# A change to a kernel

A Trainium2 kernel in raw Bass. Each change is traced through the code before it is run; then its result is given, and at the end why.

## The kernel

This version passes the check below. Parts that the changes do not touch are left out, as marked.

~~~python
import concourse.bass as bass
from concourse import mybir
from contextlib import ExitStack
P = 128
D = 128
HID = 256
HALF = 64
BLK = 4
GROUP = P * BLK
CHUNKS = (12, 5, 2)
MAX_MAIN = CHUNKS[0]
OVER = 8
RING = 4
EPS = 1e-5
ALPHA = 0.2
REC = 4
# ... lines 17 to 21 left out
AX = mybir.AxisListType
def slot(group, ring):
    return group[1] % ring
def turn(group, ring):
    t, k = group
    return t * (RING // ring) + k // ring
def number(group):
    return group[0] * RING + group[1]
def before(group):
    return (group[1] - 2) % RING, group[0] + (group[1] - 2) // RING + 1
def static(group):
    return isinstance(group[0], int)
def very_first(group):
    return static(group) and number(group) == 0
def ahead(group, n):
    return (group[0], group[1] + n)
class Shape:
    def __init__(self, nodes, edges):
        self.nodes, self.edges = nodes, edges
# ... lines 41 to 48 left out
        self.table = self.groups + RING + 2
        cuts = [c for c in (RING * (self.groups // 96), RING * (self.groups * 20 // 256)) if c >= 2 * RING]
        cuts = [0] + cuts + [self.groups]
        self.spans = [(a, b, m) for a, b, m in zip(cuts, cuts[1:], CHUNKS[-len(cuts) + 1:])]
def gnn_kernel(nc, x, src, dst, edge_weight, W1l, b1l, W1r, W2cat, b2l, C1, c1, C2, c2, gamma, beta,
# ... lines 54 to 62 left out
    with ExitStack() as ctx:
        def sb(name, shape, dt=F32):
            return ctx.enter_context(nc.sbuf_tensor(name, shape, dt))
        k = {}
        k["table"] = sb("group_table", [1, s.table * REC], I32)
        k["base"] = sb("group_base", [P, s.table])
        k["iota"] = sb("node_of_column", [P, GROUP])
        k["ident"] = sb("identity", [P, P])
# ... lines 71 to 75 left out
        k["W2"] = sb("W2_s", [P, 2, 2 * D])
# ... lines 77 to 79 left out
        k["C2"] = sb("C2_s", [HALF + 1, D])
# ... lines 81 to 91 left out
        for kind, x_of, rows, to, projected in (
                ("sage1", x, x, y_dram, p_dram), ("sage2", y_dram, p_dram, x1_dram, None),
                ("contrast", x1_dram, x1_dram, x2_dram, None), ("basis", x2_dram, x2_dram, x3_dram, None),
                ("weighted", x3_dram, x3_dram, out, None)):
            for span in s.spans:
                node_pass(nc, s, k, kind, span, records, x_of, rows, to, projected)
def setup(nc, s, k, src, dst, edge_weight, W1l, b1l, W1r, W2cat, b2l, C1, c1, C2, c2, gamma, beta,
          bases, comp, root, bias, V1, v1, V2, v2, records):
    E, J, T = s.edges, s.per_part, s.table
    with ExitStack() as ctx:
        def sb(name, shape, dt=F32):
            return ctx.enter_context(nc.sbuf_tensor(name, shape, dt))
        def sem(name):
            return ctx.enter_context(nc.semaphore("setup_" + name))
# ... lines 106 to 109 left out
        dst_f = sb("dst_f", [P, J])
        next_f = sb("next_f", [P, J])
        rec = sb("rec", [P, J, REC], I32)
# ... lines 113 to 119 stand in the diff
        w_acc = sb("w_acc", [P, 2, D])
        bound = sb("bound", [1, T + 1])
# ... lines 122 to 125 left out
        rounds_f = sb("rounds_f", [1, T + 1])
        zero_f = sb("zero_f", [1, T + 1])
        prefix_f = sb("prefix_f", [1, T + 1])
        sums = ctx.enter_context(nc.psum_tensor("bound_sums", [1, 512], F32))
# ... lines 130 to 132 left out
        cleared = sem("cleared")
        iotas = sem("iotas")
        step = sem("vector_step")
# ... lines 136 to 181 left out
        def _(dve):
# ... lines 183 to 187 left out
            dve.tensor_copy(k["base"][:, :], base_i[:, :])
# ... lines 189 to 191 left out
            dve.tensor_copy(next_f[:, :], next_i[:, :]).then_inc(step, 1)
            dve.wait_ge(step, 3)
# ... lines 194 to 207 stand in the diff
            def link(ins):
                nonlocal n
                n += 1
                ins.then_inc(step, 1)
# ... lines 212 to 230 left out
            for a, b, _ in s.spans:
                link(dve.tensor_tensor_scan(prefix_f[:, a + 1:b], rounds_f[:, a + 1:b], zero_f[:, a + 1:b], 0.0, ALU.add, ALU.add))
            tab = k["table"][:, :].rearrange("a (g c) -> a g c", c=REC)
# ... lines 234 to 239 stand in the diff
                to = k["W"][:, :] if b == 7 else w_acc[:, b % 2, :]
                link(dve.scalar_tensor_tensor(to, bases_s[:, b, :], comp_s[:, b:b + 1], w_acc[:, (b - 1) % 2, :], ALU.mult, ALU.add))
        @block.tensor
        def _(pe):
            pe.wait_ge(counted, 1)
            pe.matmul(sums[:, 0:T + 1], ones[:, :], below[:, :], start=True, stop=True).then_inc(summed, 1)
def node_pass(nc, s, k, kind, span, records, x_dram, rows_dram, out_dram, p_dram):
    base_group, end_group, MAIN = span
    GROUPS = end_group - base_group
    LAG = {"sage1": 1, "sage2": 0, "contrast": 2, "basis": 1, "weighted": 1}[kind]
    KEEP = RING if kind == "contrast" else 2
    X_AHEAD = 3
    normed = kind != "sage2"
    node_major = kind in ("sage1", "sage2", "contrast")
    degree = kind == "sage1"
# ... lines 255 to 261 stand in the diff
        def pb(name, cols):
            return ctx.enter_context(nc.psum_tensor(f"{kind}{base_group}_{name}", [P, cols], F32))
        made = []
        def sem(name):
            made.append(nc.alloc_semaphore(f"{kind}{base_group}_{name}"))
            return made[-1]
        def sems(name, n):
            return [sem(f"{name}{i}") for i in range(n)]
        meta = sb("meta", [P, RING, MAIN, REC], I32)
# ... lines 271 to 277 stand in the diff
        st = sb("bn", [P, cols, 6])
        mv = sb("mean_var", [P, 2, cols, 2])
# ... lines 280 to 292 left out
        o_s = sb("out_tile", [P, 2, BLK, D])
        zero_s = sb("zero", [1, 1])
        tick_s = sb("tick", [1, 2])
# ... lines 296 to 302 stand in the diff
        st_o = sb("obn", [P, OVER, 6])
        mv_o = sb("omean_var", [P, OVER, 2])
# ... lines 305 to 307 left out
        if degree:
            deg = sb("deg", [P, BLK])
            invg = sb("inv_deg", [P, BLK])
            mean = sb("mean", [P, BLK, D])
            hT = sb("hT", [P, GROUP])
# ... lines 313 to 331 stand in the diff
            hc = sb("hiddenT", [HALF + 1, GROUP])
            e_s = sb("enhanced", [P, 2, BLK, D])
# ... lines 334 to 338 left out
            tr = pb("transposed", 512)
            hid = pb("hidden", 512)
            outp = pb("out", 512)
        if kind == "basis":
            aT = sb("aggT", [P, GROUP])
            hT = sb("hT", [P, GROUP])
            tr = pb("transposed", 512)
            outp = pb("out", 512)
        if kind == "weighted":
# ... lines 348 to 350 left out
            outp = pb("out", 512)
        meta_in = sems("meta_in", RING)
        x_in = sems("x_in", RING)
        raw_in = [sems(f"raw_in{c}_", RING) for c in range(MAIN)]
# ... lines 355 to 359 left out
        coef = sem("coef")
        relset = sem("rel")
        rows_ready = sems("rows_ready", RING)
        lo_ready = sems("lo_ready", RING)
        h_ready = sems("h_ready", RING)
        xb_ready = sems("xb_ready", RING)
        agg_done = sems("agg_done", RING)
        agg_free = sem("agg_free")
        out_ready = sems("out_ready", 2)
        stored = sems("stored", 2)
        cleared = sem("cleared")
# ... lines 371 to 383 left out
        o_lo = sem("olo_ready")
        o_agg = sem("oagg_done")
        if weighted:
            unweighted = sem("unweighted")
# ... lines 388 to 399 stand in the diff
                         "mv2_done", "coef2", "n_ready", "ng_ready", "o_var"],
            "basis": ["hT_psum", "hT_ready", "aT_ready", "out_psum"],
            "weighted": ["zT_ready", "hid_psum", "gT_ready", "out_psum"],
        }[kind]}
# ... lines 404 to 434 stand in the diff
                before = table(eng, group, 2, most * s.table)
                with eng.Fori(0, n) as i:
                    body(i, before + i)
        def rows_of(dram, g, n=GROUP):
            return dram[bass.ds(g * GROUP, n), :].rearrange("(p b) f -> p (b f)", b=BLK)
# ... lines 440 to 445 stand in the diff
                sp.wait_ge(seg[r], u)
                if weighted:
                    sp.wait_ge(lo_ready[r], u)
                    sp.wait_ge(rows_ready[r], u)
                first = table(sp, group, 0, s.edges)
# ... lines 451 to 453 left out
            def load_x(group, where, parts=P):
                r, u = slot(group, RING), turn(group, RING)
                if normed:
                    sp.wait_ge(xb_ready[r], u)
                    sp.wait_ge(h_ready[r], u)
                else:
                    sp.wait_ge(out_ready[slot(group, 2)], done(turn(group, 2) - 1))
# ... lines 461 to 466 stand in the diff
                elif g == s.tail_group and s.tail:
                    load_x(group, g, s.tail // BLK)
# ... lines 469 to 474 stand in the diff
                    first = table(sp, group, 0, s.edges)
                    before = table(sp, group, 2, s.table * most)
                    with sp.Fori(0, n) as i:
# ... lines 478 to 482 left out
                        at = first + MAIN * P + i * (OVER * P)
# ... lines 484 to 502 left out
            def step(group):
                overflow(group)
                load_x(ahead(group, X_AHEAD), node_group(ahead(group, X_AHEAD)))
                store_if(ahead(group, -LAG))
                load_meta(ahead(group, 5))
            def last(group):
                overflow(group)
                x_or_tail(ahead(group, X_AHEAD))
                store_if(ahead(group, -LAG))
                load_meta(ahead(group, 5))
# ... lines 513 to 521 left out
            for q in range(2):
                n = (full + 1 - q) // 2
# ... lines 524 to 534 stand in the diff
            pool.memset(zero_s[:, :], 0.0).then_inc(zeroed, 1)
            pool.memset(tick_s[:, 0:1], 0.0).then_inc(tick, 1)
# ... lines 537 to 546 stand in the diff
                pool.memset(exponents_o[:, :], -0.5)
                pool.memset(exponents[:, 0:cols], -0.5)
                pool.memset(exponents[:, cols:cols + BLK], 0.5)
                pool.memset(exponents[:, cols + BLK:powers], -0.5).then_inc(cleared, 1)
                pool.wait_ge(cleared, 2)
            def carry(n, sem_):
# ... lines 553 to 558 stand in the diff
                if not normed:
# ... lines 560 to 562 left out
                for c in range(MAIN):
                    pool.indirect_dma_start(raw[:, r, c, :], None, rows_dram,
# ... lines 565 to 570 stand in the diff
                b = k[bias_of[kind]][:, :]
# ... lines 572 to 587 left out
            def raise_powers(n):
# ... lines 589 to 597 stand in the diff
            def times_gamma(group):
                pool.wait_ge(dense["n_ready"], number(group) + 1)
                p = ahead(group, -1)
                pool.wait_ge(out_ready[slot(p, 2)], turn(p, 2) + 1)
                pool.tensor_tensor(ng_s[:, :, :], n_s[:, :, :], k["gamma"][:, :].unsqueeze(1).to_broadcast([P, BLK, D]),
                                   ALU.mult).then_inc(dense["ng_ready"], 1)
            def step(group):
                rounds_of(pool, group, overflow)
                gather(ahead(group, 4))
                if normed:
                    add_bias(ahead(group, 1))
                if kind == "contrast":
                    if not (static(group) and number(group) < 2):
                        times_gamma(ahead(group, -2))
                    raise_powers(ahead(group, 2))
# ... lines 613 to 620 left out
            if kind == "contrast":
                times_gamma(ahead(final_group, -1))
                raise_powers(ahead(final_group, 3))
                times_gamma(final_group)
# ... lines 625 to 630 stand in the diff
                dve.wait_ge(x_in[r], (turn(group, RING) + 1) * 16)
                if kind != "contrast":
                    dve.wait_ge(std_ready, done(g - 1))
# ... lines 634 to 642 left out
                if kind == "contrast":
                    dve.wait_ge(moments, g + 1)
                    dve.wait_ge(dense["pow_done"], done(g - 1))
                    ins = dve.tensor_scalar(pow_x[:, slot(group, 2), 0:cols], mv[:, slot(group, 2), :, 1], EPS, None, ALU.add)
# ... lines 647 to 652 stand in the diff
                dve.wait_ge(h_ready[slot(p, RING)], turn(p, RING) + 1)
                dve.wait_ge(rows_ready[slot(p, RING)], turn(p, RING) + 1)
# ... lines 655 to 661 left out
                dve.tensor_tensor(rel[:, q, :], mf[:, r, :, 1], k["base"][:, bass.ds(g + base_group, 1)].to_broadcast([P, MAIN]), ALU.subtract
                                  ).then_inc(relset, 1)
# ... lines 664 to 682 left out
            def overflow(group):
# ... lines 684 to 686 left out
                    dve.tensor_tensor(rel_o[:, :], mof[:, :, 1], k["base"][:, bass.ds(g, 1)].to_broadcast([P, OVER]), ALU.subtract
                                      ).then_inc(o_rel, 1)
                def body(i, o):
# ... lines 690 to 723 left out
                    of = msg_o[:, :, :] if normed else raw_o[:, :, :]
# ... lines 725 to 730 stand in the diff
                low_parts(group)
            def out_sum(group):
# ... lines 733 to 741 left out
                dve.tensor_tensor(o_s[:, q, :, :], term, xb[:, slot(group, RING), :, :], ALU.add).then_inc(out_ready[q], 1)
            def copy_hT(group, read):
                dve.wait_ge(dense["hT_psum"], number(group) + 1)
                dve.wait_ge(dense[read], number(group))
# ... lines 746 to 772 stand in the diff
                g, q = number(group), slot(group, 2)
                dve.wait_ge(dense["sq_done"], g + 1)
                dve.wait_ge(dense["pow_done"], g + 1)
                dve.tensor_reduce(pow_x[:, q, cols:cols + BLK], sq[:, :, :], AX.X, ALU.add).then_inc(dense["ssq_done"], 1)
# ... lines 777 to 808 left out
            def step(group):
                g, q, r = number(group), slot(group, 2), slot(group, RING)
                d = dense
                prev = None if very_first(group) else ahead(group, -1)
# ... lines 813 to 815 left out
                if kind == "sage1":
# ... lines 817 to 820 left out
                    if prev:
                        out_sum(prev)
# ... lines 823 to 833 stand in the diff
                    second = None if static(group) and number(group) < 2 else ahead(group, -2)
                    ln_coefficients(ahead(group, 1))
                    if second:
# ... lines 837 to 848 stand in the diff
                    if prev:
# ... lines 850 to 855 left out
                if kind == "weighted":
# ... lines 857 to 860 left out
                    dve.tensor_copy(zT[:, :], agg_of(group)).then_inc(d["zT_ready"], 1)
                    ln_coefficients(ahead(group, 2))
                    prepare(ahead(group, 1))
# ... lines 864 to 871 stand in the diff
            if normed:
# ... lines 873 to 885 left out
            if LAG:
                out_sum(final_group)
# ... lines 888 to 893 stand in the diff
                act.activation(std[:, :], mv[:, slot(group, 2), :, 1], ACT.Sqrt, bias=k["eps"][:, 0:1]).then_inc(std_ready, 1)
            def normal_rows(to, hi_to, of, bias, scale, weight, ready, count):
                ins = act.activation(to, of, ACT.Relu, bias=bias, scale=scale)
                if weighted:
                    ins.then_inc(ready, 1)
                    act.wait_ge(ready, count)
# ... lines 900 to 905 stand in the diff
                if weighted:
                    p = ahead(group, -2)
                    act.wait_ge(lo_ready[slot(p, RING)], turn(p, RING) + 1)
# ... lines 909 to 913 left out
                else:
                    for c in range(MAIN):
                        act.wait_ge(raw_in[c][r], (turn(group, RING) + 1) * 16)
# ... lines 917 to 922 stand in the diff
                    act.wait_ge(dense["e_done"], done(g - 3))
# ... lines 924 to 932 left out
            def overflow(i, o):
# ... lines 934 to 946 left out
                else:
                    for j in range(OVER):
                        act.wait_ge(raw_o_in[j], (o + 1) * 16)
                    last = act.activation(hi_o[:, :, 0:D], raw_o[:, :, :], ACT.Copy)
# ... lines 951 to 957 stand in the diff
            def tanh(group):
                act.wait_ge(dense["pow_done"], number(group) + 3)
                act.wait_ge(dense["ta_done"], number(group))
# ... lines 961 to 970 left out
            def step(group):
                g, q = number(group), slot(group, 2)
# ... lines 973 to 980 stand in the diff
                    own(nxt)
                    if prev:
# ... lines 983 to 989 stand in the diff
                        act.activation(HT[:, m, :], hid[:, m * 512:(m + 1) * 512], ACT.Relu, bias=k["b1l"][:, m:m + 1]).then_inc(d[ready], 1)
                if kind == "contrast":
# ... lines 992 to 998 stand in the diff
                    act.activation(hc[0:HALF, :], hid[0:HALF, :], ACT.Relu, bias=k["c1"][:, 0:1]).then_inc(d["hc_ready"], 1)
                    own(nxt)
                if kind == "basis":
                    ln_std(ahead(group, 2))
                    own(nxt)
                if kind == "weighted":
                    ln_std(ahead(group, 2))
                    act.wait_ge(d["hid_psum"], g + 1)
                    act.wait_ge(d["out_psum"], g)
                    act.activation(gT[:, :], hid[:, :], ACT.Relu, bias=k["v1"][:, 0:1]).then_inc(d["gT_ready"], 1)
                    own(nxt)
# ... lines 1010 to 1019 left out
            if kind == "contrast":
                tanh(final_group)
                enhanced_norm(ahead(final_group, -1))
                enhanced_norm(final_group)
# ... lines 1024 to 1045 stand in the diff
                for j in range(OVER):
                    ins = sum_chunk(group, S_o[:, j, :], hi_o[:, j, :], lo_o[:, j, :], False, False)
                ins.then_inc(o_agg, 1)
            def transposes(psum, of):
# ... lines 1050 to 1083 stand in the diff
                    for c in range(1, MAIN):
                        sum_chunk(group, S[:, q, c, :], hi[:, q, c, :], lo[:, q, c, :], False, False)
                    pe.wait_ge(h_ready[r], turn(group, RING) + 1)
                    for b in range(BLK):
                        ins = pe.matmul(agg_of(group)[:, b * P:(b + 1) * P], h[:, q, b, :], k["ident"][:, :], start=False, stop=b == BLK - 1,
                                        skip_group_check=True)
                    ins.then_inc(agg_done[r], 1)
# ... lines 1091 to 1098 stand in the diff
                    return
                for c in range(1, MAIN):
# ... lines 1101 to 1117 stand in the diff
                    pe.wait_ge(d["mT_ready"], g + 1)
                    for m, name in enumerate(("hid_a", "hid_b")):
# ... lines 1120 to 1134 stand in the diff
                    pe.wait_ge(out_ready[(q + 1) % 2], turn(ahead(group, 1), 2))
                    for b in range(BLK):
                        pe.matmul(outp[:, b * D:(b + 1) * D], hT[:, b * P:(b + 1) * P], k["root"][:, :], start=True, stop=False)
# ... lines 1138 to 1146 stand in the diff
def kernel(**inputs):
    import numpy as np
# ... lines 1149 to 1174 left out
~~~

## The check

Each version is built for the chip and then run in the instruction-level simulator with its race detector on. The run must end, and the outputs must be finite and agree with the reference within bounds. A version can fail by a data race, a semaphore race, a deadlock, NaN or inf, wrong values, a read of memory that it has not written, or a refusal by the build. The simulator fills memory that was never written with NaN and refuses most reads of bytes that still belong to an earlier tile.

## Change 1, to the kernel above

~~~diff
--- before.py
+++ after.py
@@ -113,7 +113,8 @@
         base_i = sb("base_i", [P, T], I32)
         iota_i = sb("iota_i", [P, GROUP], I32)
         below = sb("below", [P, T + 1])
-        hit = sb("hit", [P, J])
+        hits = sb("hits", [P, 2, J])
+        hit = hits[:, 0, :]
         ones = sb("ones", [P, 1])
         bases_s = sb("bases_s", [P, 8, D])
         comp_s = sb("comp_s", [P, 8])
@@ -194,14 +195,16 @@
             dve.tensor_copy(rec[:, :, 0], src_i[:, :])
             dve.tensor_copy(rec[:, :, 1], dst_f[:, :].bitcast(I32))
             dve.tensor_copy(rec[:, :, 2], w_in[:, :].bitcast(I32)).then_inc(built, 1)
-            dve.tensor_tensor(hit[:, :], next_f[:, :], dst_f[:, :], ALU.is_lt).then_inc(step, 1)
+            dve.tensor_tensor(hit, next_f[:, :], dst_f[:, :], ALU.is_lt).then_inc(step, 1)
             dve.wait_ge(step, 4)
-            dve.tensor_reduce(below[:, T:T + 1], hit[:, :], AX.X, ALU.add).then_inc(step, 1)
+            dve.tensor_reduce(below[:, T:T + 1], hit, AX.X, ALU.add).then_inc(step, 1)
             dve.wait_ge(step, 5)
             for g in range(T):
-                dve.tensor_scalar(hit[:, :], dst_f[:, :], float(g * GROUP), 0.0, ALU.is_lt, ALU.add,
+                if g >= 2:
+                    dve.wait_ge(step, 4 + g)
+                dve.tensor_scalar(hits[:, g % 2, :], dst_f[:, :], float(g * GROUP), 0.0, ALU.is_lt, ALU.add,
                                   accum_out=below[:, g:g + 1]).then_inc(step, 1)
-                dve.wait_ge(step, 6 + g)
+            dve.wait_ge(step, 5 + T)
             dve.tensor_scalar(hit[:, 0:1], hit[:, 0:1], 0.0, None, ALU.mult).then_inc(counted, 1)
             dve.wait_ge(summed, 1)
             n = 6 + T - 1
@@ -234,6 +237,8 @@
             dve.tensor_copy(tab[:, :, 0], lo_f[:, :])
             dve.tensor_copy(tab[:, :, 1], rounds_i[:, :])
             dve.tensor_copy(tab[:, :, 2], prefix_f[:, 0:T])
+            for a, b, _ in s.spans:
+                dve.tensor_tensor(tab[:, a:a + 1, 3], prefix_f[:, b - 1:b], rounds_f[:, b:b + 1], ALU.add)
             dve.wait_ge(consts_in, 16 * len(consts))
             link(dve.tensor_scalar(w_acc[:, 0, :], bases_s[:, 0, :], comp_s[:, 0:1], None, ALU.mult))
             for b in range(1, 8):
@@ -255,7 +260,6 @@
     weighted = kind == "weighted"
     final = kind == "weighted"
     cols = MAIN + BLK
-    width = D + 2 if degree else D
     with ExitStack() as ctx:
         def sb(name, shape, dt=F32):
             return ctx.enter_context(nc.sbuf_tensor(f"{kind}{base_group}_{name}", shape, dt))
@@ -271,7 +275,7 @@
         raw = sb("raw", [P, RING, MAIN, D])
         xin = sb("xin", [P, RING, BLK, D])
         msg = sb("msg", [P, 2, MAIN, D])
-        hi = sb("msg_hi", [P, 2, MAIN, width], F32R)
+        hi = sb("msg_hi", [P, 2, MAIN, D], F32R)
         lo = sb("msg_lo", [P, 2, MAIN, D], F32R)
         rel = sb("rel_dst", [P, 2, MAIN])
         S = sb("onehot", [P, 2, MAIN, GROUP], F32R)
@@ -296,7 +300,7 @@
         meta_o = sb("ometa", [P, OVER, REC], I32)
         raw_o = sb("oraw", [P, OVER, D])
         msg_o = sb("omsg", [P, OVER, D])
-        hi_o = sb("omsg_hi", [P, OVER, width], F32R)
+        hi_o = sb("omsg_hi", [P, OVER, D], F32R)
         lo_o = sb("omsg_lo", [P, OVER, D], F32R)
         rel_o = sb("orel_dst", [P, OVER])
         S_o = sb("oonehot", [P, OVER, GROUP], F32R)
@@ -313,19 +317,22 @@
             mT = sb("meanT", [P, GROUP])
             HT = sb("hiddenT", [P, 2, GROUP])
             p_s = sb("p_tile", [P, 2, BLK, D])
-            agg = pb("agg", 1024)
-            tr = pb("transposed", 1024)
+            ones = sb("ones", [P, 2], F32R)
+            deg_row = sb("deg_row", [2, GROUP])
+            degrees = pb("degrees", 512)
+            tr = pb("transposed", 512)
             hid = pb("hidden", 1024)
             outp = pb("out", 1024)
-            sums = agg[:, :].rearrange("p (k c) -> p k c", k=2)[:, :, 0:2 * width].rearrange("p k (j c) -> p k j c", c=width)
-        else:
-            sum_banks = pb("agg", 1024)
+        sum_banks = pb("agg", 512 if degree else 1024)
+        if node_major:
+            aggT = sb("aggT_copy", [P, GROUP])
+            agg = pb("agg_rows", 512)
         if kind == "sage2":
             invg = sb("inv_deg", [P, BLK])
         if kind == "contrast":
             invg = sb("inv_deg", [P, BLK])
             diff = sb("diff", [P, BLK, D])
-            sq = sb("sq", [P, BLK, D])
+            sq = diff
             th = sb("tanh", [P, BLK])
             ta = sb("alpha_tanh", [P, BLK])
             hT = sb("hT", [P, GROUP])
@@ -388,12 +395,14 @@
             o_unweighted = sem("ounweighted")
         else:
             unweighted = o_unweighted = None
+        aggT_copied = sem("aggT_copied")
+        agg_rows = sem("agg_rows_done")
         if degree:
             p_ready = sems("p_ready", 2)
             p_stored = sems("p_stored", 2)
         dense = {n: sem(n) for n in {
-            "sage1": ["deg_max", "inv_done", "mean_ready", "hT_psum", "mT_psum", "hT_ready", "mT_ready", "hid_a",
-                      "hid_b", "HT_a", "HT_b", "out_psum"],
+            "sage1": ["deg_row_copied", "deg_columns", "deg_max", "inv_done", "mean_ready", "hT_psum", "mT_psum", "hT_ready", "mT_ready", "hid_a",
+                      "hid_b", "HT_a", "HT_b", "p_psum", "out_psum"],
             "sage2": ["inv_copied"],
             "contrast": ["inv_copied", "diff_done", "sq_done", "ssq_done", "pow_clear", "pow_in", "pow_done", "tanh_done",
                          "ta_done", "hT_psum", "hT_ready", "hid_psum", "hc_ready", "out_psum", "e_done", "st2_done",
@@ -404,31 +413,43 @@
         passed = ExitStack()
         block = passed.enter_context(nc.Block())
         def agg_of(group):
-            q = slot(group, 2)
-            return agg[:, :] if degree else sum_banks[:, q * 512:(q + 1) * 512]
+            q = 0 if degree else slot(group, 2)
+            return sum_banks[:, q * 512:(q + 1) * 512]
         mf = meta[:, :, :, :].bitcast(F32)
         mof = meta_o[:, :, :].bitcast(F32)
         def node_group(group):
             return number(group) + base_group
+        def past_end(group):
+            return static(group) and number(group) >= GROUPS
         def done(count):
             return max(count, 0) if isinstance(count, int) else count
+        looks_for_rounds = [True]
         def quads(eng, step, last=None):
             turns = GROUPS // RING
-            end = turns if last is None else turns - 1
-            for q in range(RING):
-                step((0, q))
-            if end > 1:
-                with eng.Fori(1, end) as t:
-                    for q in range(RING):
-                        step((t, q))
-            if last is not None:
+            def run():
                 for q in range(RING):
-                    last((turns - 1, q))
+                    step((0, q))
+                if turns > 2:
+                    with eng.Fori(1, turns - 1) as t:
+                        for q in range(RING):
+                            step((t, q))
+                for q in range(RING):
+                    (last or step)((turns - 1, q))
+            most = -(-s.edges // (OVER * P))
+            rounds = table(eng, (0, 0), 3, most * s.table)
+            looks_for_rounds[0] = False
+            with eng.If(rounds == 0):
+                run()
+            looks_for_rounds[0] = True
+            with eng.If(rounds > 0):
+                run()
         final_group = (GROUPS // RING - 1, RING - 1)
         def table(eng, group, word, most):
             at = node_group(group) * REC + word
             return eng.value_load(k["table"][0:1, bass.ds(at, 1)], min_val=0, max_val=most)
         def rounds_of(eng, group, body):
+            if not looks_for_rounds[0]:
+                return
             most = -(-s.edges // (OVER * P))
             n = table(eng, group, 1, most)
             with eng.If(n > 0):
@@ -440,6 +461,8 @@
         @block.sync
         def _(sp):
             def load_meta(group):
+                if past_end(group):
+                    return
                 r, u = slot(group, RING), turn(group, RING)
                 for c in range(MAIN):
                     sp.wait_ge(raw_in[c][r], u * 16)
@@ -461,6 +484,8 @@
                 sp.dma_start(xin[0:parts, r, :, :].rearrange("p b f -> p (b f)"), rows_of(x_dram, where, parts * BLK)
                              ).then_inc(x_in[r], 16)
             def x_or_tail(group):
+                if past_end(group):
+                    return
                 g = node_group(group)
                 if g < s.tail_group or (x_dram.shape[0] > s.nodes and g < s.groups):
                     load_x(group, g)
@@ -469,6 +494,8 @@
                 else:
                     load_x(group, 0)
             def overflow(group):
+                if not looks_for_rounds[0]:
+                    return
                 most = -(-s.edges // (OVER * P))
                 n = table(sp, group, 1, most)
                 with sp.If(n > 0):
@@ -524,11 +551,8 @@
                 sp.wait_ge(stored[q], 16 * n)
                 if degree:
                     sp.wait_ge(p_stored[q], 16 * n)
-            for r in range(RING):
-                sp.wait_ge(meta_in[r], 16 * ((GROUPS + 5 + RING - 1 - r) // RING))
-                sp.wait_ge(x_in[r], 16 * ((GROUPS + X_AHEAD + RING - 1 - r) // RING))
-                for c in range(MAIN):
-                    sp.wait_ge(raw_in[c][r], 16 * ((GROUPS + 4 + RING - 1 - r) // RING))
+            if GROUPS > 3 * RING:
+                sp.wait_ge(meta_in[0], 16 * (GROUPS // RING + 1))
         bias_of = {"sage1": "b2l", "contrast": "beta", "basis": "bias", "weighted": "v2"}
         @block.gpsimd
         def _(pool):
@@ -537,10 +561,7 @@
             pool.memset(tick_s[:, 1:2], 0.0).then_inc(o_tick, 1)
             pool.wait_ge(zeroed, 1)
             if degree:
-                for pad in (hi[:, :, :, D:D + 2], hi_o[:, :, D:D + 2]):
-                    one = pad.bitcast(F32)
-                    pool.memset(one[..., 0:1], 1.0)
-                    pool.memset(one[..., 1:2], 0.0).then_inc(cleared, 1)
+                pool.memset(ones[:, :].bitcast(F32), 1.0).then_inc(cleared, 1)
             if kind == "contrast":
                 pool.memset(hc[HALF:HALF + 1, :], 1.0).then_inc(cleared, 1)
                 pool.wait_ge(cleared, 1)
@@ -553,6 +574,8 @@
                 pool.wait_ge(sem_, n)
                 pool.tensor_tensor(tick_s[:, 0:1], zero_s[:, :], zero_s[:, :], ALU.add).then_inc(sem_, 1)
             def gather(group):
+                if past_end(group):
+                    return
                 r, u = slot(group, RING), turn(group, RING)
                 pool.wait_ge(meta_in[r], (u + 1) * 16)
                 pool.wait_ge(rows_ready[r], u)
@@ -565,6 +588,8 @@
                                             bass.IndirectOffsetOnAxis(ap=meta[:, r, c, 0:1], axis=0)
                                             ).then_inc(raw_in[c][r], 16)
             def add_bias(group):
+                if past_end(group):
+                    return
                 r, q = slot(group, RING), slot(group, 2)
                 pool.wait_ge(x_in[r], (turn(group, RING) + 1) * 16)
                 pool.wait_ge(out_ready[q], done(turn(group, 2) - 1))
@@ -589,9 +614,10 @@
                 q, g = slot(n, 2), number(n)
                 pool.wait_ge(dense["pow_in"], g + 1)
                 p = ahead(n, -2)
-                pool.wait_ge(coef, done(g - 1))
-                pool.wait_ge(h_ready[slot(p, RING)], done(turn(p, RING) + 1))
-                pool.wait_ge(rows_ready[slot(p, RING)], done(turn(p, RING) + 1))
+                if not past_end(p):
+                    pool.wait_ge(coef, done(g - 1))
+                    pool.wait_ge(h_ready[slot(p, RING)], done(turn(p, RING) + 1))
+                    pool.wait_ge(rows_ready[slot(p, RING)], done(turn(p, RING) + 1))
                 pool.wait_ge(dense["tanh_done"], done(g - 3))
                 pool.wait_ge(dense["n_ready"], done(g - 4))
                 pool.tensor_tensor(rstd[:, q, :], pow_x[:, q, :], exponents[:, :], ALU.pow).then_inc(dense["pow_done"], 1)
@@ -625,6 +651,8 @@
         @block.vector
         def _(dve):
             def ln_moments(group):
+                if past_end(group):
+                    return
                 r, g = slot(group, RING), number(group)
                 for c in range(MAIN):
                     dve.wait_ge(raw_in[c][r], (turn(group, RING) + 1) * 16)
@@ -647,6 +675,8 @@
                     if static(group) and g < 2:
                         ins.then_inc(dense["pow_in"], 1)
             def ln_coefficients(group):
+                if past_end(group):
+                    return
                 q, g = slot(group, 2), number(group)
                 dve.wait_ge(dense["pow_done"] if kind == "contrast" else std_ready, g + 1)
                 p = ahead(group, -2)
@@ -725,6 +755,8 @@
                     dve.tensor_tensor(lo_o[:, :, :], of, hi_o[:, :, 0:D].bitcast(F32), ALU.subtract).then_inc(o_lo, 1)
                 rounds_of(dve, group, body)
             def prepare(group):
+                if past_end(group):
+                    return
                 w, need = before(group)
                 dve.wait_ge(agg_done[w], need)
                 one_hot(group)
@@ -746,27 +778,32 @@
                 dve.tensor_copy(hT[:, :], tr[:, 0:GROUP]).then_inc(dense["hT_ready"], 1)
             def degree_mean(group):
                 g = number(group)
-                dve.wait_ge(agg_done[slot(group, RING)], turn(group, RING) + 1)
-                dve.tensor_scalar(deg[:, :].rearrange("p (k j) -> p k j", k=2), sums[:, :, :, D], 1.0, None, ALU.max
+                dve.wait_ge(dense["deg_columns"], g + 1)
+                dve.tensor_scalar(deg[:, :], degrees[:, 0:2 * BLK].rearrange("p (b c) -> p b c", c=2)[:, :, 0], 1.0, None, ALU.max
                                   ).then_inc(dense["deg_max"], 1)
                 dve.wait_ge(dense["deg_max"], g + 1)
                 dve.reciprocal(k["inv"][:, bass.ds(node_group(group) * BLK, BLK)], deg[:, :])
                 dve.reciprocal(invg[:, :], deg[:, :]).then_inc(dense["inv_done"], 1)
                 dve.wait_ge(dense["inv_done"], g + 1)
                 dve.wait_ge(dense["mT_psum"], g)
-                dve.tensor_tensor(mean[:, :, :].rearrange("p (k j) f -> p k j f", k=2), sums[:, :, :, 0:D],
-                                  invg[:, :].rearrange("p (k j) -> p k j", k=2).unsqueeze(3).to_broadcast([P, 2, 2, D]), ALU.mult
-                                  ).then_inc(dense["mean_ready"], 1)
+                dve.wait_ge(agg_rows, g + 1)
+                dve.tensor_tensor(mean[:, :, :], agg[:, :].rearrange("p (b f) -> p b f", b=BLK),
+                                  invg[:, :].unsqueeze(2).to_broadcast([P, BLK, D]), ALU.mult).then_inc(dense["mean_ready"], 1)
             def inverse_degree(group):
+                p = ahead(group, -1)
+                if kind == "contrast":
+                    dve.wait_ge(dense["diff_done"], number(group))
+                else:
+                    dve.wait_ge(out_ready[slot(p, 2)], turn(p, 2) + 1)
                 dve.tensor_copy(invg[:, :], k["inv"][:, bass.ds(node_group(group) * BLK, BLK)]).then_inc(dense["inv_copied"], 1)
                 dve.wait_ge(dense["inv_copied"], number(group) + 1)
             def neighbour_difference(group):
                 inverse_degree(group)
-                dve.wait_ge(agg_done[slot(group, RING)], turn(group, RING) + 1)
-                dve.wait_ge(dense["sq_done"], number(group))
+                dve.wait_ge(agg_rows, number(group) + 1)
+                dve.wait_ge(dense["ssq_done"], number(group))
                 dve.wait_ge(h_ready[slot(group, RING)], turn(group, RING) + 1)
                 for b in range(BLK):
-                    last = dve.scalar_tensor_tensor(diff[:, b, :], agg_of(group)[:, b * D:(b + 1) * D], invg[:, b:b + 1],
+                    last = dve.scalar_tensor_tensor(diff[:, b, :], agg[:, b * D:(b + 1) * D], invg[:, b:b + 1],
                                                     h[:, slot(group, KEEP), b, :], ALU.mult, ALU.subtract)
                 last.then_inc(dense["diff_done"], 1)
             def square_sum(group):
@@ -823,11 +860,11 @@
                 if kind == "sage2":
                     prepare(ahead(group, 1))
                     inverse_degree(group)
-                    dve.wait_ge(agg_done[r], turn(group, RING) + 1)
+                    dve.wait_ge(agg_rows, g + 1)
                     dve.wait_ge(x_in[r], (turn(group, RING) + 1) * 16)
                     dve.wait_ge(stored[q], turn(group, 2) * 16)
                     for b in range(BLK):
-                        last = dve.scalar_tensor_tensor(o_s[:, q, b, :], agg_of(group)[:, b * D:(b + 1) * D], invg[:, b:b + 1],
+                        last = dve.scalar_tensor_tensor(o_s[:, q, b, :], agg[:, b * D:(b + 1) * D], invg[:, b:b + 1],
                                                         xin[:, r, b, :], ALU.mult, ALU.add)
                     last.then_inc(out_ready[q], 1)
                 if kind == "contrast":
@@ -837,12 +874,12 @@
                         enhanced_coefficients(second)
                     neighbour_difference(group)
                     copy_hT(group, "hid_psum")
+                    prepare(ahead(group, 1))
                     if prev:
                         enhance(prev)
                     square_sum(group)
                     if prev:
                         enhanced_moments(prev)
-                    prepare(ahead(group, 1))
                     if second:
                         out_sum(second)
                 if kind == "basis":
@@ -864,8 +901,6 @@
             dve.sem_inc(o_seg, 1)
             dve.sem_inc(o_lo, 1)
             dve.sem_inc(o_coef, 1)
-            if degree:
-                dve.wait_ge(cleared, 2)
             if kind == "contrast":
                 dve.memset(pow_x[:, :, :], 1.0).then_inc(dense["pow_clear"], 1)
                 dve.wait_ge(dense["pow_clear"], 1)
@@ -888,6 +923,8 @@
         @block.scalar
         def _(act):
             def ln_std(group):
+                if past_end(group):
+                    return
                 g = number(group)
                 act.wait_ge(moments, g + 1)
                 act.wait_ge(rstd_ready, g)
@@ -900,6 +937,8 @@
                     return act.activation(hi_to, to, ACT.Copy, scale=weight)
                 return act.activation(hi_to, of, ACT.Relu, bias=bias, scale=scale)
             def rows(group):
+                if past_end(group):
+                    return
                 r, q, g = slot(group, RING), slot(group, 2), number(group)
                 w, need = before(group)
                 act.wait_ge(agg_done[w], need)
@@ -917,6 +956,8 @@
                     last = act.activation(hi[:, q, :, 0:D], raw[:, r, :, :], ACT.Copy)
                 last.then_inc(rows_ready[r], 1)
             def own(group):
+                if past_end(group):
+                    return
                 r, q, g = slot(group, RING), slot(group, 2), number(group)
                 act.wait_ge(coef, g + 1)
                 if kind == "contrast":
@@ -951,7 +992,7 @@
                 last.then_inc(o_rows, 1)
             def projection(group):
                 q = slot(group, 2)
-                act.wait_ge(dense["out_psum"], number(group) + 1)
+                act.wait_ge(dense["p_psum"], number(group) + 1)
                 act.wait_ge(p_stored[q], turn(group, 2) * 16)
                 op = outp[:, 0:GROUP].rearrange("p (b c) -> p b c", b=BLK)
                 act.activation(p_s[:, q, :, :], op, ACT.Copy).then_inc(p_ready[q], 1)
@@ -973,8 +1014,15 @@
                 d = dense
                 nxt, prev = ahead(group, 1), None if very_first(group) else ahead(group, -1)
                 rounds_of(act, group, overflow)
+                if node_major:
+                    act.wait_ge(agg_done[slot(group, RING)], turn(group, RING) + 1)
+                    act.wait_ge(agg_rows, g)
+                    act.activation(aggT[:, :], agg_of(group), ACT.Copy).then_inc(aggT_copied, 1)
                 if kind == "contrast" and prev:
                     tanh(prev)
+                if degree:
+                    act.wait_ge(d["deg_columns"], g)
+                    act.activation(deg_row[:, :], degrees[0:2, :], ACT.Copy).then_inc(d["deg_row_copied"], 1)
                 rows(nxt)
                 if kind == "sage1":
                     ln_std(ahead(group, 2))
@@ -983,7 +1031,7 @@
                         projection(prev)
                     act.wait_ge(d["mT_psum"], g + 1)
                     act.wait_ge(d["hid_b"], g)
-                    act.activation(mT[:, :], tr[:, GROUP:2 * GROUP], ACT.Copy).then_inc(d["mT_ready"], 1)
+                    act.activation(mT[:, :], tr[:, :], ACT.Copy).then_inc(d["mT_ready"], 1)
                     for m, (psum, ready) in enumerate((("hid_a", "HT_a"), ("hid_b", "HT_b"))):
                         act.wait_ge(d[psum], g + 1)
                         act.wait_ge(d["out_psum"], g)
@@ -992,7 +1040,6 @@
                     if not (static(group) and number(group) < 2):
                         enhanced_norm(ahead(group, -2))
                     act.wait_ge(d["diff_done"], g + 1)
-                    act.wait_ge(d["ssq_done"], g)
                     act.activation(sq[:, :, :], diff[:, :, :], ACT.Square).then_inc(d["sq_done"], 1)
                     act.wait_ge(d["hid_psum"], g + 1)
                     act.wait_ge(d["out_psum"], g)
@@ -1024,22 +1071,10 @@
         @block.tensor
         def _(pe):
             def sum_chunk(group, S_c, hi_c, lo_c, first, last):
-                agg = agg_of(group)
-                if node_major:
-                    for b in range(BLK):
-                        W_ = S_c[:, b * P:(b + 1) * P]
-                        if degree:
-                            at = (b // 2) * 512 + (b % 2) * width
-                            one = first and b % 2 == 0
-                        else:
-                            at = b * D
-                            one = first and b == 0
-                        pe.matmul(agg[:, at:at + width], W_, hi_c[:, 0:width], start=one, stop=False, skip_group_check=True)
-                        ins = pe.matmul(agg[:, at:at + D], W_, lo_c, start=False, stop=last, skip_group_check=True)
-                else:
-                    pe.matmul(agg, hi_c, S_c, start=first, stop=False, skip_group_check=True)
-                    ins = pe.matmul(agg, lo_c, S_c, start=False, stop=last, skip_group_check=True)
-                return ins
+                if degree:
+                    pe.matmul(degrees[0:2, :], ones[:, :], S_c, start=first, stop=last, skip_group_check=True)
+                pe.matmul(agg_of(group), hi_c, S_c, start=first, stop=False, skip_group_check=True)
+                return pe.matmul(agg_of(group), lo_c, S_c, start=False, stop=last, skip_group_check=True)
             def overflow(group, i, o):
                 pe.wait_ge(o_lo, o + 2)
                 pe.wait_ge(o_seg, o + 2)
@@ -1050,34 +1085,57 @@
                 for b in range(BLK):
                     ins = pe.transpose(psum[:, b * P:(b + 1) * P], of[:, b, :], k["ident"][:, :])
                 return ins
-            def outputs(group):
+            def sum_rows(group):
+                g = number(group)
+                if degree:
+                    pe.wait_ge(dense["deg_row_copied"], g + 1)
+                    pe.wait_ge(dense["mean_ready"], g)
+                elif kind == "contrast":
+                    pe.wait_ge(dense["diff_done"], g)
+                else:
+                    p = ahead(group, -1)
+                    pe.wait_ge(out_ready[slot(p, 2)], turn(p, 2) + 1)
+                pe.wait_ge(aggT_copied, g + 1)
+                for b in range(BLK):
+                    ins = pe.transpose(agg[:, b * D:(b + 1) * D], aggT[:, b * P:(b + 1) * P], k["ident"][:, :])
+                ins.then_inc(agg_rows, 1)
+                if degree:
+                    for b in range(BLK):
+                        ins = pe.transpose(degrees[:, 2 * b:2 * b + 2], deg_row[:, b * P:(b + 1) * P], k["ident"][0:2, 0:2])
+                    ins.then_inc(dense["deg_columns"], 1)
+            def enhanced(group):
+                pe.wait_ge(dense["hc_ready"], number(group) + 1)
+                pe.wait_ge(cleared, 1)
+                pe.wait_ge(dense["e_done"], number(group))
+                for b in range(BLK):
+                    ins = pe.matmul(outp[:, b * D:(b + 1) * D], hc[:, b * P:(b + 1) * P], k["C2"][:, :], start=True, stop=True)
+                ins.then_inc(dense["out_psum"], 1)
+            def outputs(group, half):
                 g, prev = number(group), ahead(group, -1)
                 pe.wait_ge(dense["HT_a"], g + 1)
                 pe.wait_ge(dense["HT_b"], g + 1)
-                pe.wait_ge(out_ready[slot(prev, 2)], turn(prev, 2) + 1)
-                pe.wait_ge(p_ready[slot(prev, 2)], turn(prev, 2) + 1)
-                for half in range(2):
-                    for b in range(BLK):
-                        at = half * GROUP + b * D
-                        for m in range(2):
-                            ins = pe.matmul(outp[:, at:at + D], HT[:, m, b * P:(b + 1) * P],
-                                            k["W2"][:, m, half * D:(half + 1) * D], start=m == 0, stop=m == 1)
-                ins.then_inc(dense["out_psum"], 1)
+                read = out_ready if half else p_ready
+                pe.wait_ge(read[slot(prev, 2)], turn(prev, 2) + 1)
+                for b in range(BLK):
+                    at = half * GROUP + b * D
+                    for m in range(2):
+                        ins = pe.matmul(outp[:, at:at + D], HT[:, m, b * P:(b + 1) * P],
+                                        k["W2"][:, m, half * D:(half + 1) * D], start=m == 0, stop=m == 1)
+                ins.then_inc(dense["out_psum" if half else "p_psum"], 1)
             def step(group):
                 g, q, r = number(group), slot(group, 2), slot(group, RING)
                 d = dense
                 pe.wait_ge(lo_ready[r], turn(group, RING) + 1)
                 pe.wait_ge(seg[r], turn(group, RING) + 1)
                 if kind == "sage1":
-                    pe.wait_ge(d["mean_ready"], g)
+                    pe.wait_ge(aggT_copied, g)
+                    pe.wait_ge(d["deg_max"], g)
                 elif kind == "basis":
                     pe.wait_ge(d["aT_ready"], done(g - 1))
                 elif kind == "weighted":
                     pe.wait_ge(d["zT_ready"], done(g - 1))
-                elif kind == "contrast":
-                    pe.wait_ge(d["diff_done"], done(g - 1))
                 else:
-                    pe.wait_ge(out_ready[q], turn(group, 2))
+                    pe.wait_ge(aggT_copied, done(g - 1))
                 sum_chunk(group, S[:, q, 0, :], hi[:, q, 0, :], lo[:, q, 0, :], True, False)
                 rounds_of(pe, group, lambda i, o: overflow(group, i, o))
                 if kind == "weighted":
@@ -1091,8 +1149,9 @@
                     pe.wait_ge(d["zT_ready"], g + 1)
                     pe.wait_ge(d["gT_ready"], g)
                     pe.matmul(hid[:, :], k["V1"][:, :], zT[:, :], start=True, stop=True).then_inc(d["hid_psum"], 1)
+                    p = ahead(group, -1)
                     pe.wait_ge(d["gT_ready"], g + 1)
-                    pe.wait_ge(out_ready[(q + 1) % 2], turn(ahead(group, 1), 2))
+                    pe.wait_ge(out_ready[slot(p, 2)], turn(p, 2) + 1)
                     for b in range(BLK):
                         ins = pe.matmul(outp[:, b * D:(b + 1) * D], gT[:, b * P:(b + 1) * P], k["V2"][:, :], start=True, stop=True)
                     ins.then_inc(d["out_psum"], 1)
@@ -1101,17 +1160,23 @@
                     ins = sum_chunk(group, S[:, q, c, :], hi[:, q, c, :], lo[:, q, c, :], False, c == MAIN - 1)
                 ins.then_inc(agg_done[r], 1)
                 if kind == "sage2":
+                    sum_rows(group)
                     return
                 pe.wait_ge(h_ready[r], turn(group, RING) + 1)
                 pe.wait_ge(d["hT_ready"], g)
+                if kind == "sage1":
+                    pe.wait_ge(d["mT_ready"], g)
                 transposes(tr[:, 0:GROUP], h[:, slot(group, KEEP), :, :]).then_inc(d["hT_psum"], 1)
+                if kind == "sage1" and not very_first(group):
+                    outputs(ahead(group, -1), 0)
+                if kind in ("sage1", "contrast"):
+                    sum_rows(group)
                 if kind == "sage1":
                     if not very_first(group):
-                        outputs(ahead(group, -1))
+                        outputs(ahead(group, -1), 1)
                     pe.wait_ge(d["mean_ready"], g + 1)
-                    pe.wait_ge(d["mT_ready"], g)
-                    transposes(tr[:, GROUP:2 * GROUP], mean[:, :, :]).then_inc(d["mT_psum"], 1)
                     pe.wait_ge(d["hT_ready"], g + 1)
+                    transposes(tr[:, :], mean[:, :, :]).then_inc(d["mT_psum"], 1)
                     pe.wait_ge(d["HT_b"], g)
                     for m in range(2):
                         pe.matmul(hid[:, m * 512:(m + 1) * 512], k["W1r"][:, m * P:(m + 1) * P], hT[:, :], start=True, stop=False)
@@ -1120,15 +1185,11 @@
                         pe.matmul(hid[:, m * 512:(m + 1) * 512], k["W1l"][:, m * P:(m + 1) * P], mT[:, :], start=False, stop=True
                                   ).then_inc(d[name], 1)
                 if kind == "contrast":
+                    if not very_first(group):
+                        enhanced(ahead(group, -1))
                     pe.wait_ge(d["hT_ready"], g + 1)
                     pe.wait_ge(d["hc_ready"], g)
                     pe.matmul(hid[0:HALF, :], k["C1"][:, :], hT[:, :], start=True, stop=True).then_inc(d["hid_psum"], 1)
-                    pe.wait_ge(d["hc_ready"], g + 1)
-                    pe.wait_ge(cleared, 1)
-                    pe.wait_ge(d["e_done"], g)
-                    for b in range(BLK):
-                        ins = pe.matmul(outp[:, b * D:(b + 1) * D], hc[:, b * P:(b + 1) * P], k["C2"][:, :], start=True, stop=True)
-                    ins.then_inc(d["out_psum"], 1)
                 if kind == "basis":
                     pe.wait_ge(d["hT_ready"], g + 1)
                     pe.wait_ge(d["aT_ready"], g + 1)
@@ -1138,9 +1199,14 @@
                         ins = pe.matmul(outp[:, b * D:(b + 1) * D], aT[:, b * P:(b + 1) * P], k["W"][:, :], start=False, stop=True)
                     ins.then_inc(d["out_psum"], 1)
             pe.sem_inc(o_agg, 1)
+            if degree:
+                pe.wait_ge(cleared, 1)
             quads(pe, step)
+            if kind == "contrast":
+                enhanced(final_group)
             if kind == "sage1":
-                outputs(final_group)
+                outputs(final_group, 0)
+                outputs(final_group, 1)
         passed.close()
         nc.clear_and_free_semaphores(made)
         nc.all_engine_barrier()
~~~

### Trace

1. Inventory in the diff's order.
- Setup: `hit` becomes slot 0 of `hits[P,2,J]`, and the count loop alternates slots with `wait_ge(step, 4 + g)`.
- Setup: word 3 of `tab` gets the span's total rounds.
- `width` goes. `hi` and `hi_o` shrink to D.
- sage1 PSUM becomes `degrees` 512, `tr` 512, `hid` 1024, `outp` 1024, `sum_banks` 512, `agg` 512. sage2 and contrast gain `agg`.
- New SBUF: `aggT`, `ones`, `deg_row`. `sq = diff`.
- New semaphores: `aggT_copied`, `agg_rows`, `deg_row_copied`, `deg_columns`, `p_psum`.
- `quads` runs two versions under `If`, with the last turn static. `past_end` guards are added, and the final SP waits are cut.
- DVE, ACT and PE steps are reordered around `sum_rows`, `enhanced` and `outputs(group, half)`.

2. Does the setup loop let two writes meet in one slot? `step` is 5 at entry, and trip g raises it to 6+g. Trip 0 writes slot 0, whose earlier reader finished at 5. Trip 1 writes slot 1. Trip 2 waits for 6, which is trip 0's completion. Trip T-1 waits for T+3, which is trip T-3's. After the loop, 5+T means trip T-1 is complete, before `hit[:, 0:1]` is touched and `counted` rises. The later `n = 6 + T - 1` is the same value. Ordered.

3. Is word 3 right, and written before use? The scan gives `prefix_f[g]` as the sum of `rounds_f[a+1..g]`, so the rounds of group j sit at `rounds_f[j+1]`. The total for a..b-1 is `prefix_f[b-1] + rounds_f[b]`, which is the added line. It lands at `tab[a,3]`, and `table(eng, (0, 0), 3, ...)` reads `base_group*4+3`, the same word. The scan is wrapped in `link`, whose wait part is left out, as is the code between. Index b is at most groups, inside T+1.

4. PSUM. sage1 uses 1+1+2+2+1+1 = 8 banks, exactly all. Contrast uses 2+1+1+1+1 = 6 and sage2 uses 3. For SBUF, sage1 grows by `aggT` 2048, `deg_row` 2048 and `ones` 8 bytes, less the pad. Contrast, with four `h` slots, `e_s`, `diff`, `hc` and the norm tiles, appears at least as large, and it trades `sq` for `aggT` at no growth. Setup grows by 4J bytes; J is not printed, so that total cannot be formed.

5. Loop turns. With GROUPS = 8, turns = 2: static turns 0 and 1, no loop. Meta loads ahead by 5 from groups 0..3 reach 5..8, and 8 is skipped. With GROUPS = 52, turns = 13 and `Fori(1, 12)` ends at t = 11. Its last step, number 47, loads meta for 52 because a dynamic group is never `past_end`. That is slot 0, load number 14. The final wait is `16 * (52 // 4 + 1)`, 14 loads, so the one extra transfer is drained. Gather ahead by 4 reaches 51, x ahead by 3 reaches 50, and ahead by 1 or 2 stays inside. Turn 12 skips the rest. The other DMA semaphores are waited on by consumers of real groups. The cuts with three chunk sizes give 8 first and much larger spans after.

6. Does the contrast tail still count out? For n = GROUPS+1, p = GROUPS-1: `coef` must reach GROUPS, which the real coefficients supply. For n = GROUPS+2, p is past the end and the waits are skipped, so no missing increment is awaited. At n = GROUPS the wait for `coef` GROUPS-1 and `h_ready` of GROUPS-2 already protects slot 0 of `rstd`. Skipped moments leave older finite `pow_x` values. The later increments of `pow_in` are left out.

7. Is the `degrees` bank safe? The first matmul of group g waits `deg_max` >= g, the DVE read of the previous columns. ACT copies rows 0:2 after `agg_done`; `ones.T @ S` precedes that increment on PE, and the Trainium skill (TensorE) has matmuls complete in program order. Transposes wait `deg_row_copied` >= g+1. DVE waits `deg_columns`. ACT rewrites `deg_row` only after `deg_columns` >= g. Transposing [2,128] with a 2x2 identity gives [128,2] at columns 2b, and DVE reads column 0 of each pair. The next `start` overwrites rows 0:2, so accumulation starts clean. `ones` is filled before PE passes `cleared` >= 1, its sole increment in sage1 in printed code.

8. The sum banks. sage1 has one: PE waits `aggT_copied` >= g before group g. The others have two: in sage2 and contrast `aggT_copied` >= g-1 covers group g-2. ACT rewrites `aggT` after `agg_rows` >= g. The `agg` bank is freed by `mean_ready`, `diff_done` or `out_ready` of g-1. For sage2 group 0, p = (0,-1) gives slot 1 and turn -1+1 = 0, so nothing blocks. Layout: `hi.T @ S` is features by nodes, and the transposes restore nodes by features at b*D.

9. `tr` shared in sage1. Rows of `h` go in after `mT_ready` >= g. DVE copies, and PE waits `hT_ready` >= g+1 before transposing `mean` into it. ACT waits `mT_psum`. No overlap. `invg` is rewritten after `deg_columns`, which PE raises only after `mean_ready` >= g, so the old reader has finished.

10. Can sage1 deadlock? At step g PE needs `HT_b` of g-1 and `p_ready` of g-2, both from ACT step g-1. Then `sum_rows` needs the two copies at the head of ACT step g. `outputs(g-1,1)` needs `out_ready` of g-2, and only then does PE wait for `mean_ready` g+1. DVE can do `out_sum(prev)` and `degree_mean` in either order. ACT's `projection(prev)` needs `p_psum` g, issued before `sum_rows`. HT is rewritten after `out_psum` >= g, issued after half 0 too. The closing `outputs(final_group, 0)` and `(…, 1)` complete the counts.

11. Can contrast deadlock? PE: transposes, `sum_rows(g)`, `enhanced(g-1)`, then the hidden matmul. `enhanced(g-1)` needs `hc_ready` g and `e_done` g-1, both from step g-1. DVE's `prepare(g+1)` now precedes `enhance(g-1)`. It needs ACT's `rows(g+1)`, which follows `tanh(g-1)`; that needs `ta_done` g-1 from `enhance(g-2)`, and `pow_done` g+2, raised by Pool in step g-1. No arc returns to `enhance(g-1)`. ACT's hc write waits `out_psum` >= g, so `hc` is not overwritten early.

12. `sq = diff`: ACT squares in place after `diff_done`; DVE reduces after `sq_done`; the next difference waits `ssq_done` >= g. Whether `enhance` reads `diff` lies in lines left out, though it is named only as the input of the square in what is printed. Weighted's new `out_ready` wait equals the old value: for g = 1, slot 0, turn 1.

13. The two `If` arms read one register, and the flag only removes overflow code when the total is 0, where every `n > 0` would be false. Whether `rounds == 0` forms a condition is not shown by the Trainium skill.

14. Weighing: no printed order fails. The riskiest new access is the transposes' write into `degrees`, closed by `pe.wait_ge(dense["deg_row_copied"], g + 1)` and, for the next group, by `pe.wait_ge(d["deg_max"], g)`. Remaining doubt lies in setup space and the hidden lines. The forecast is a pass.

Verdict before the run: it passes the check (chance of passing: 77 in 100).

### Result

The version passed the check.

## Why change 1 passed

A near version was refused by the build:

~~~text
AssertionError: ran out of SBUF while allocating tensor contrast0_normed_gamma (dt.float32[128, 4, 128]); need 2048B, have 1984B (base=227360, top=229344)
  line 1234, in kernel: gnn_kernel(nc, *args, out)
  line 97, in gnn_kernel: node_pass(nc, s, k, kind, span, records, x_of, rows, to, projected)
  line 345, in node_pass: ng_s = sb("normed_gamma", [P, BLK, D])
  line 265, in sb: return ctx.enter_context(nc.sbuf_tensor(f"{kind}{base_group}_{name}", shape, dt))
~~~

From that version to this one:

~~~diff
--- before.py
+++ after.py
@@ -333,5 +333,5 @@
             invg = sb("inv_deg", [P, BLK])
             diff = sb("diff", [P, BLK, D])
-            sq = sb("sq", [P, BLK, D])
+            sq = diff
             th = sb("tanh", [P, BLK])
             ta = sb("alpha_tanh", [P, BLK])
@@ -552,5 +552,5 @@
                 if degree:
                     sp.wait_ge(p_stored[q], 16 * n)
-            if GROUPS > 2 * RING:
+            if GROUPS > 3 * RING:
                 sp.wait_ge(meta_in[0], 16 * (GROUPS // RING + 1))
         bias_of = {"sage1": "b2l", "contrast": "beta", "basis": "bias", "weighted": "v2"}
@@ -791,4 +791,9 @@
                                   invg[:, :].unsqueeze(2).to_broadcast([P, BLK, D]), ALU.mult).then_inc(dense["mean_ready"], 1)
             def inverse_degree(group):
+                p = ahead(group, -1)
+                if kind == "contrast":
+                    dve.wait_ge(dense["diff_done"], number(group))
+                else:
+                    dve.wait_ge(out_ready[slot(p, 2)], turn(p, 2) + 1)
                 dve.tensor_copy(invg[:, :], k["inv"][:, bass.ds(node_group(group) * BLK, BLK)]).then_inc(dense["inv_copied"], 1)
                 dve.wait_ge(dense["inv_copied"], number(group) + 1)
@@ -796,5 +801,5 @@
                 inverse_degree(group)
                 dve.wait_ge(agg_rows, number(group) + 1)
-                dve.wait_ge(dense["sq_done"], number(group))
+                dve.wait_ge(dense["ssq_done"], number(group))
                 dve.wait_ge(h_ready[slot(group, RING)], turn(group, RING) + 1)
                 for b in range(BLK):
@@ -1036,5 +1041,4 @@
                         enhanced_norm(ahead(group, -2))
                     act.wait_ge(d["diff_done"], g + 1)
-                    act.wait_ge(d["ssq_done"], g)
                     act.activation(sq[:, :, :], diff[:, :, :], ACT.Square).then_inc(d["sq_done"], 1)
                     act.wait_ge(d["hid_psum"], g + 1)
~~~

The tightest place was SBUF in the contrast pass. This change adds `aggT = sb("aggT_copy", [P, GROUP])`, which is 512 fp32 or 2048 B per partition. `sq = diff` removes a `[P, BLK, D]` tensor of 4 x 128 x 4 = 2048 B, so the contrast pass does not grow from a kernel that fitted.

The near version kept a separate `sq`. At `ng_s` its base was 227360 and 1984 B remained of 2048 B, so it was short by 64 B. The alias lowers that base to 225312; `ng_s` then ends at 227360 and leaves 1984 B. The deciding limit comes from the message, the sizes from the code.

The alias is sound in the printed order. ACT squares in place after `diff_done`, and `square_sum` reads after `sq_done`. The next difference waits on `dve.wait_ge(dense["ssq_done"], number(group))`, where the near version waited only on `sq_done`. ACT's own `ssq_done` wait could go, because `diff_done` of group g now follows that reduction. The alias with the old `sq_done` wait was not run. There the Vector engine issues both the reduction's read and the next difference's write, with its own wait on `inv_copied` between them, and whether the race detector accepts that is not shown.

On a chip. No chip run of this version is shown, and a pass in the simulator leaves that open.

The trace in hindsight. Step 4 decided the space question with "trades `sq` for `aggT` at no growth" (2048 B each way), and step 12 closed the alias with `ssq_done`. Step 4 never found how narrow contrast was, and its "appears at least as large" for sage1 against contrast was a guess; sage1 grows by 2048 + 2048 + 8 - 256 = 3848 B at `MAIN` 12. Step 5's "give 8 first" rests on a group count not printed. Steps 3, 6, 11 and 12 lean on left-out lines. The pass settles the fit of sage1 and of setup, the acceptance of `rounds == 0`, and, for the simulator only, that `enhance` works with the alias.

To carry over. When a change adds a tile to a pass whose SBUF is nearly full and pays for it by aliasing another, match the bytes added and removed, then check that the next overwrite waits for the last reader of the aliased result.
